# A change to a kernel

A Trainium2 kernel in raw Bass. Each change is traced through the code before it is run; then its result is given, and at the end why.

## The inputs

From the reference program:

~~~python
kernel_name = 'mk_seq_postln_d1_jaxref_r4_b9ac87'
~~~

The reference program's inputs, by name, type and shape:

~~~text
L0_attn_x: float32 [4, 1024, 256]
L0_attn_Wq: float32 [256, 256]
L0_attn_Wk: float32 [256, 256]
L0_attn_Wv: float32 [256, 512]
L0_attn_Wg: float32 [256, 512]
L0_attn_gk_w1: float32 [256, 16]
L0_attn_gk_w2: float32 [16, 256]
L0_attn_gk_b: float32 [256]
L0_attn_Wo: float32 [512, 256]
L0_attn_rms_w: float32 [128]
L0_ffn_w1_w: float32 [1024, 256]
L0_ffn_w1_s: float32 [1024]
L0_ffn_w2_w: float32 [1024, 256]
L0_ffn_w2_s: float32 [1024]
L0_ffn_h1_w: float32 [1024, 1024]
L0_ffn_h1_s: float32 [1024]
L0_ffn_h2_w: float32 [1024, 1024]
L0_ffn_h2_s: float32 [1024]
L0_ffn_w3_w: float32 [256, 1024]
L0_ffn_w3_s: float32 [256]
~~~

## The kernel

This version passes the check below. Parts that the changes do not touch are left out, as marked.

~~~python
import numpy as np
import concourse.bass as bass
from concourse import mybir
from contextlib import ExitStack
F32 = mybir.dt.float32
F32R = mybir.dt.float32r
I32 = mybir.dt.int32
ALU = mybir.AluOpType
ACT = mybir.ActivationFunctionType
AX = mybir.AxisListType.X
P = 128
B, T, D = 4, 1024, 256
H, HK, HV = 4, 64, 128
LR = 16
DV = H * HV
C = 128
NT = T // C
TOK = B * C
KC = D // P
HP = H // 2
G = HP * B
LEVELS = 7
HID = 1024
MC = HID // P
EPS = 1e-5
GATE_NORM = 16.0
NQ = HP * 8
NL = HP * 7
NG = 15
N123 = 2 * KC * HID + MC * D
NH = MC * HID
LOOKS = 4
NCHECK = NT * LOOKS
CW = (N123 + 2 * NH) // NCHECK
def level_masks():
    m = np.zeros((P, LEVELS, 64), np.float32)
    for l in range(LEVELS):
        s = 1 << l
        for col in range(64):
            block = col // s
            m[2 * s * block:2 * s * block + s, l, col] = 1.0
    return m
def build(nc, x, xT, w_attn, w_o, gk1, gk2, gk_b, rms_w, w123, wh1, wh2, s_in, w3_s, consts, level_mask, out):
    ctx = ExitStack()
    with ctx:
        def sem(name):
            return ctx.enter_context(nc.semaphore(name))
        def sb_in(scope):
            return lambda name, shape, dt=F32: scope.enter_context(nc.sbuf_tensor(name, shape, dt))
        sb = sb_in(ctx)
        ps = ctx.enter_context(nc.psum_tensor("ps", [P, 8, 512], F32))
        bank_g = [0, 1, 2]
        bank_x = 3
        bank_o = [4, 5]
# ... lines 55 to 57 left out
        def x1_tile(t):
            return x1[:, bass.ds(t * (B * D), B * D)]
        def x1_row(t, b):
            return x1[:, bass.ds(t * (B * D) + b * D, D)]
# ... lines 62 to 66 left out
        flag_i = sb("flag_i", [P, 1], I32)
# ... lines 68 to 77 left out
        rrms = small[:, 96:112]
        flag_p = small[:, 112:113]
        flag_f = small[:, 113:114]
        unequal = small[:, 120:120 + NCHECK]
# ... lines 82 to 111 left out
        rounded = a_("rounded", [P, CW], F32R)
        stage = a_("stage", [P, 2, CW])
        wo_hi = a_("wo_hi", [P, H, D], F32R)
        wo_lo = a_("wo_lo", [P, H, D], F32R)
        og = a_("og", [P, B, DV])
# ... lines 117 to 124 left out
        def total(l):
            n = C >> l
            if l == 0:
                return decay[:, :, :]
            flat = tot[:, :, :].rearrange("p g c -> p (g c)")
            return flat[:, tot_at[l]:tot_at[l] + G * n].rearrange("p (g n) -> p g n", g=G)
# ... lines 131 to 147 left out
        dw = nc.dram_tensor("dw", [P, N123 + 2 * NH], F32, kind="Internal").ap()
        consts_in = sem("consts_in")
        gates_in = sem("gates_in")
        wqk_in = sem("wqk_in")
        wrest_in = sem("wrest_in")
        copied = sem("copied")
        w123_in = sem("w123_in")
        wh1_in = sem("wh1_in")
        wh2_in = sem("wh2_in")
        stage_in = [sem("stage_in0"), sem("stage_in1")]
        rounded_done = sem("rounded_done")
        checked = sem("checked")
        flag_done = sem("flag_done")
# ... lines 161 to 191 left out
        og_ready = sem("og_ready")
# ... lines 193 to 201 left out
        rrms_done = sem("rrms_done")
# ... lines 203 to 205 left out
        flag_local = sem("flag_local")
        flag_all = sem("flag_all")
# ... lines 208 to 228 left out
        def wait_alone(eng, semaphore, value):
            eng.wait_ge(semaphore, value)
            eng.sem_inc(passed[eng.engine], 1)
        def g_vg(t, j):
            return t * NG + (7 + j)
        def g_next(t, j):
            return t * NG + (15 + j)
        @block.sync
        def _(sp):
# ... lines 238 to 246 left out
            sp.dma_start(rms[:], rms_w.partition_broadcast(P)).then_inc(consts_in, 16)
            sp.dma_start(w3s[:], w3_s.partition_broadcast(P)).then_inc(consts_in, 16)
            sp.dma_start(scales[:], s_in).then_inc(consts_in, 16)
            sp.dma_start(dw[:, 0:N123], w123).then_inc(copied, 16)
            sp.dma_start(dw[:, N123:N123 + NH], wh1).then_inc(copied, 16)
            sp.dma_start(dw[:, N123 + NH:], wh2).then_inc(copied, 16)
            sp.wait_ge(copied, 48)
            sp.dma_start(w123r[:].bitcast(F32), dw[:, 0:N123]).then_inc(w123_in, 16)
            def stage_piece(t, i, free=True):
                if free:
                    sp.wait_ge(checked, t * LOOKS + i - 1)
                sp.dma_start(stage[:, i % 2, :], dw[:, bass.ds(t * LOOKS * CW + i * CW, CW)]).then_inc(stage_in[i % 2], 16)
            def tile_loads(t, more_x=True, first=False):
                stage_piece(t, 0, free=not first)
                stage_piece(t, 1, free=not first)
                if more_x:
                    sp.wait_ge(x_split, t + 1)
                    sp.dma_start(xs[:], xT[bass.ds(t + 1, 1)].rearrange("o p c n -> (o p) c n")).then_inc(x_in, 16)
                if not first:
                    sp.wait_ge(y_out, t * B)
                sp.dma_start(xtok[:], x[:, bass.ds(t * C, C), :].rearrange("b p d -> p b d")).then_inc(xtok_in, 16)
                stage_piece(t, 2)
                stage_piece(t, 3)
            tile_loads(0, first=True)
            with sp.Fori(1, NT - 1) as t:
                tile_loads(t)
            tile_loads(NT - 1, more_x=False)
            sp.wait_ge(g_done, g_vg(NT - 1, 8))
            sp.wait_ge(lev_out, NT * NL)
            sp.dma_start(wh1r[:].bitcast(F32), dw[:, N123:N123 + NH].rearrange("p (c n) -> p c n", c=MC)).then_inc(wh1_in, 16)
            sp.wait_ge(o_done, NT * B)
            sp.dma_start(wh2r[:].bitcast(F32), dw[:, N123 + NH:].rearrange("p (c n) -> p c n", c=MC)).then_inc(wh2_in, 16)
            with sp.Fori(0, NT) as t:
                sp.wait_ge(y2_ready, t + 1)
# ... lines 281 to 284 left out
        def _(pe):
            def split_product(dst, pairs):
                n = 3 * len(pairs)
                i = 0
                for w_hi, w_lo, x_h, x_l in pairs:
                    for a, b in ((w_hi, x_h), (w_hi, x_l), (w_lo, x_h)):
                        last = nc.tensor.matmul(dst, a, b, start=i == 0, stop=i == n - 1)
                        i += 1
                return last
            def feature_group(n, j, t_is_first=False):
                if not (t_is_first and j < 3):
                    pe.wait_ge(g_out, n - 2)
# ... lines 297 to 310 left out
                last.then_inc(g_done, 1)
            def token_group(t, j):
                pe.wait_ge(g_out, g_vg(t, j) - 2)
                b = j % B
                off = 2 * D if j < B else 4 * D
                last = split_product(ps[:, bank_g[(7 + j) % 3], :], [
                    (x_hi[:, c, b * C:(b + 1) * C], x_lo[:, c, b * C:(b + 1) * C],
                     wa_hi[:, c, off:off + DV], wa_lo[:, c, off:off + DV]) for c in range(KC)])
                last.then_inc(g_done, 1)
            def level(t, l, first=False):
                s = 1 << l
                for hp in range(HP):
                    pe.wait_ge(q_ready, t * NQ + HP * l + hp + 1)
                    if l == 0:
                        pe.wait_ge(g_out, t * NG + 7)
                        if not first:
                            pe.wait_ge(st_out, t * B - 1 + hp)
                    else:
                        pe.wait_ge(k_ready, t * NL + HP * (l - 1) + hp + 1)
                        pe.wait_ge(lev_out, t * NL + HP * (l - 1) + hp + 1)
                    for b in range(B):
                        g = hp * B + b
                        right = q2[:, g, :, :].rearrange("p h (n s) -> p h n s", s=2 * s)[:, :, :, s:2 * s]
                        last = nc.tensor.matmul(ps[:, bank_s[hp], b * C:(b + 1) * C], k[:, g, :], right,
                                                start=True, stop=True)
                    last.then_inc(lev_done, 1)
            def diag(t):
                pe.wait_ge(qk_ready, t + 1)
                for g in range(G):
                    last = nc.tensor.matmul(ps[:, bank_x, 2 * g:2 * g + 2], qk[:, g, :], select,
                                            start=True, stop=True)
                last.then_inc(diag_done, 1)
            def transpose_o(t, b):
                if b == 0:
                    pe.wait_ge(diag_out, t + 2)
                else:
                    pe.wait_ge(ogt_lo_out, t * B + b)
                pe.wait_ge(og_ready, t * B + b + 1)
                for h in range(H):
                    last = nc.tensor.transpose(ps[:, bank_x, h * P:(h + 1) * P],
                                               og[:, b, h * P:(h + 1) * P], ident)
                last.then_inc(ogt_done, 1)
            def project_o(t, b):
                pe.wait_ge(ogt_lo_out, t * B + b + 1)
                if b >= 2:
                    pe.wait_ge(y_out, t * B + b - 1)
                split_product(ps[:, bank_o[b % 2], 0:D], [
                    (ogt_hi[:, h, :], ogt_lo[:, h, :], wo_hi[:, h, :], wo_lo[:, h, :])
                    for h in range(H)]).then_inc(wo_done, 1)
# ... lines 360 to 397 left out
            def transpose_x1(src):
                for c in range(KC):
                    for b in range(B):
                        last = nc.tensor.transpose(ps[:, 6 + c, b * C:(b + 1) * C], src(b, c), ident)
                    last.then_inc(tp_done, 1)
            def tile(t, first=False, last=False):
                if first:
                    pe.wait_ge(w_split, 2)
                    pe.wait_ge(consts_in, 5 * 16)
                token_group(t, 0)
                level(t, 0, first)
                diag(t)
                level(t, 1)
                if not first:
                    transpose_o(t - 1, 0)
                token_group(t, 1)
                for b in range(3):
                    level(t, 2 + b)
                    if not first:
                        project_o(t - 1, b)
                        transpose_o(t - 1, b + 1)
                    token_group(t, 2 + b)
                level(t, 5)
                if not first:
                    project_o(t - 1, 3)
                token_group(t, 5)
                level(t, 6)
                token_group(t, 6)
                token_group(t, 7)
                if last:
                    pe.wait_ge(lev_out, NT * NL)
                    transpose_x1(lambda b, c: x1[:, b * D + c * P:b * D + (c + 1) * P])
                    for b in range(B):
                        attend(t, b, first)
                    return
                transpose_k(t)
                nxt = lambda j: feature_group(g_next(t, j), j)
                attend(t, 0, first)
                pe.wait_ge(x_split, t + 2)
                nxt(0)
                new_state(t, 0)
                attend(t, 1, first)
                nxt(1)
                nxt(2)
                new_state(t, 1)
                attend(t, 2, first)
                nxt(3)
                new_state(t, 2)
                attend(t, 3, first)
                nxt(4)
                new_state(t, 3)
                nxt(5)
                nxt(6)
# ... lines 451 to 463 left out
            def ffn(exact):
# ... lines 465 to 474 left out
                def last_heads(b):
                    pe.wait_ge(og_ready, (NT - 1) * B + b + 1)
                    if b == 0:
                        pe.wait_ge(o_out, NT * B)
# ... lines 479 to 484 left out
                def last_project(b):
                    pe.wait_ge(ogt_lo_out, (NT - 1) * B + b + 1)
                    if b:
                        pe.wait_ge(y_out, (NT - 1) * B + b)
                    split_product(ps[:, bank_o[1], 0:D], [
                        (ogt_hi[:, h, :], ogt_lo[:, h, :], wo_hi[:, h, :], wo_lo[:, h, :])
                        for h in range(H)]).then_inc(wo_done, 1)
                def ffn_tile(t, first=False, last=False):
                    for m in range(MC):
                        if m >= 3:
                            pe.wait_ge(ha_ready, t * MC + m - 2)
                        elif first and m == 0:
                            pe.wait_ge(g_out, NT * NG)
                            pe.wait_ge(diag_out, NT)
                            pe.wait_ge(ogt_lo_out, (NT - 1) * B)
                        elif m < 2 and not first:
                            pe.wait_ge(gelu_done, t * 2 * MC - 2 + 2 * m)
                        def ready(c):
                            if m == 0:
                                pe.wait_ge(tp_lo, t * KC + c + 1)
                        bank = pair_1[m % 3]
                        product(ps[:, bank, :], w1r, x1t_hi, x1t_lo, m, ready)
                        product(ps[:, bank + 1, :], w2r, x1t_hi, x1t_lo, m,
                                lambda c: None).then_inc(f1_done, 1)
                        if first and 2 <= m < 6:
                            last_project(m - 2)
                        if first and 1 <= m < 5:
                            last_heads(m - 1)
                    if first:
                        pe.wait_ge(wh1_in, 16)
                    for m in range(MC):
                        if m < 4:
                            pe.wait_ge(ha_ready, t * MC + MC - 1 + m // 2)
                        else:
                            pe.wait_ge(gelu_done, t * 2 * MC + m - 3)
                        def ready(c):
                            if m == 0:
                                pe.wait_ge(lo_ready, t * 3 * MC + c + 1)
                        product(ps[:, m % 4, :], wh1r, ha_hi, ha_lo, m, ready).then_inc(f23_done, 1)
                    if first:
                        pe.wait_ge(wh2_in, 16)
                    for m in range(MC):
                        pe.wait_ge(gelu_done, t * 2 * MC + MC + m - 3)
                        def ready(c):
                            if m == 0:
                                pe.wait_ge(lo_ready, t * 3 * MC + MC + c + 1)
                        product(ps[:, m % 4, :], wh2r, hb_hi, hb_lo, m, ready).then_inc(f23_done, 1)
                    if not last:
                        pe.wait_ge(xcur_ready, t + 1)
                        transpose_x1(lambda b, c: xcur[:, b, c * P:(c + 1) * P])
                    if first:
                        pe.wait_ge(y_out, NT * B)
                    for b in range(B):
                        if not (first and b < 2):
                            pe.wait_ge(f4_out, t * B + b - 1)
                        i = 0
                        for c in range(MC):
                            if b == 0:
                                pe.wait_ge(lo_ready, t * 3 * MC + 2 * MC + c + 1)
                            for half in (ha_hi, ha_lo):
                                mm = nc.tensor.matmul(
                                    ps[:, 4 + b % 2, 0:D], as_is(half[:, c, b * C:(b + 1) * C]),
                                    as_is(w3r[:, c, :]), start=i == 0, stop=i == 2 * MC - 1)
                                i += 1
                        mm.then_inc(f4_done, 1)
# ... lines 550 to 553 left out
            pe.wait_ge(w123_in, 16)
            pe.wait_ge(flag_done, 1)
            odd_weights = pe.value_load(flag_i[0:1, 0:1], min_val=0, max_val=1)
            with pe.If(odd_weights == 0):
# ... lines 558 to 561 left out
        def _(act):
            chain = [0]
            def evacuate(n, j, dst, func, **kw):
                act.wait_ge(g_done, n + 1)
                nc.scalar.activation(dst, ps[0:dst.shape[0], bank_g[j % 3], :], func, **kw).then_inc(g_out, 1)
            def half(hp):
                return slice(hp * B, (hp + 1) * B)
            def feature_out(n, j, t=None):
                if j == 0:
                    if t is not None:
                        act.wait_ge(x1_done, t)
                    evacuate(n, j, r_sb, ACT.Copy)
                elif j < 3:
                    evacuate(n, j, gl[:, half(j - 1), :].rearrange("p b c -> p (b c)"), ACT.Identity,
                             bias=gkb_sb[:, j - 1:j])
                elif j < 5:
                    evacuate(n, j, q[:, half(j - 3), :].rearrange("p b c -> p (b c)"), ACT.Copy,
                             scale=HK ** -0.5)
                else:
                    evacuate(n, j, k[:, half(j - 5), :].rearrange("p b c -> p (b c)"), ACT.Copy)
            def softplus(t, n, first=False):
                act.preload_act_table_set("natural_log_exp_and_others")
                act.wait_ge(g_out, n)
                if not first:
                    act.wait_ge(diag_done, t)
                nc.scalar.activation(ex[:], gl[:], ACT.Abs).then_inc(act_chain, 1)
                act.wait_ge(act_chain, t * 2 + 1)
                nc.scalar.activation(ex[:], ex[:], ACT.Exp, scale=-1.0).then_inc(act_chain, 1)
                act.wait_ge(act_chain, t * 2 + 2)
                nc.scalar.activation(ex[:], ex[:], ACT.Ln, bias=1.0).then_inc(ln_g, 1)
            def decays(t):
                act.wait_ge(neg_g, t + 1)
                nc.scalar.activation(decay[:], ex[:], ACT.Exp, scale=1.0 / GATE_NORM).then_inc(decay_ready, 1)
            def hi_o(t, b):
                act.wait_ge(ogt_done, t * B + b + 1)
                nc.scalar.activation(ogt_hi[:].rearrange("p h c -> p (h c)"), ps[:, bank_x, :],
                                     ACT.Copy).then_inc(ogt_hi_out, 1)
            def v_out(t, b):
                evacuate(g_vg(t, b), 7 + b, v[:, b, :], ACT.Copy)
            def gate_out(t, b):
                evacuate(g_vg(t, 4 + b), 11 + b, gate[:, b, :], ACT.Silu)
            def square(t, b):
                act.wait_ge(o_done, t * B + b + 1)
                if b:
                    act.wait_ge(o_out, t * B + b)
                nc.scalar.activation(sq[:], ps[:, bank_o[b % 2], :], ACT.Square).then_inc(sq_done, 1)
            def x1_hi(t):
                for c in range(KC):
                    act.wait_ge(tp_done, t * KC + c + 1)
                    nc.scalar.activation(x1t_hi[:, c, :], ps[:, 6 + c, :], ACT.Copy).then_inc(tp_hi, 1)
            def root_heads(t):
                act.wait_ge(rms_in, t + 1)
                nc.scalar.activation(sroot, smean, ACT.Sqrt).then_inc(rms_root, 1)
            def tile(t, first=False, last=False):
                v_out(t, 0)
                if not first:
                    root_heads(t - 1)
                    hi_o(t - 1, 0)
                for b in range(1, 4):
                    v_out(t, b)
                    if not first:
                        hi_o(t - 1, b)
                for b in range(4):
                    gate_out(t, b)
                if not first:
                    act.wait_ge(ln_in, t)
                    nc.scalar.activation(sdev, vare, ACT.Sqrt).then_inc(ln_root, 1)
                if last:
                    x1_hi(0)
                    for b in range(B):
                        square(t, b)
                    return
                for hp in range(HP):
                    act.wait_ge(kt_done, t * HP + hp + 1)
                    nc.scalar.activation(kt[:, half(hp), :].rearrange("p b c -> p (b c)"),
                                         ps[:, bank_s[hp], :], ACT.Copy).then_inc(kt_out, 1)
                nxt = lambda j: feature_out(g_next(t, j), j, None if first else t)
                square(t, 0)
                nxt(0)
                square(t, 1)
                nxt(1)
                nxt(2)
                softplus(t + 1, g_next(t, 3))
                square(t, 2)
                nxt(3)
                decays(t + 1)
                square(t, 3)
                nxt(4)
                nxt(5)
                nxt(6)
            act.wait_ge(gates_in, 3 * 16)
            for j in range(3):
                feature_out(j, j)
            softplus(0, 3, first=True)
            for j in range(3, 7):
                feature_out(j, j)
# ... lines 658 to 662 left out
            def hi_part(t, m):
                act.wait_ge(ha_ready, t * MC + m + 1)
                nc.scalar.activation(ha_hi[:, m, :], hf[:, m % 2, :], ACT.Copy).then_inc(hi1_ready, 1)
            def gelu(t, layer, m):
                j = layer * MC + m
                act.wait_ge(f23_done, t * 2 * MC + (j - MC) + 1)
                act.wait_ge(lo_ready, t * 3 * MC + j - 1)
                nc.scalar.activation(hf[:, m % 2, :], ps[:, m % 4, :], ACT.Gelu,
                                     scale=scales[:, layer + 1, m:m + 1]).then_inc(gelu_done, 1)
            def last_heads_hi(b):
                act.wait_ge(ogt_done, (NT - 1) * B + b + 1)
                nc.scalar.activation(ogt_hi[:].rearrange("p h c -> p (h c)"), ps[:, bank_o[0], :],
                                     ACT.Copy).then_inc(ogt_hi_out, 1)
            def root_y2(n):
                act.wait_ge(ln2_in, n)
                nc.scalar.activation(sdev, vare, ACT.Sqrt).then_inc(ln2_root, 1)
            def ffn_tile(t, first=False, last=False):
                for m in range(MC):
                    act.wait_ge(f1_done, t * MC + m + 1)
                    if not (first and m < 2):
                        act.wait_ge(ha_ready, t * MC + m - 1)
                    nc.scalar.activation(sil[:, m % 2, :], ps[:, pair_1[m % 3], :], ACT.Silu,
                                         scale=scales[:, 0, m:m + 1]).then_inc(sil_done, 1)
                    if m:
                        hi_part(t, m - 1)
                    if first and 2 <= m < 6:
                        last_heads_hi(m - 2)
                hi_part(t, MC - 1)
                if first:
                    act.wait_ge(ln_in, NT)
                    nc.scalar.activation(sdev, vare, ACT.Sqrt).then_inc(ln_root, 1)
                else:
                    root_y2(t)
                for m in range(MC):
                    gelu(t, 1, m)
                for m in range(MC):
                    gelu(t, 2, m)
                if not last:
                    x1_hi(t + 1)
# ... lines 702 to 708 left out
        def _(dve):
            def split_x(t):
                dve.wait_ge(x_in, t * 16 + 16)
                nc.vector.tensor_copy(x_hi[:], xs[:]).then_inc(xh_done, 1)
                dve.wait_ge(xh_done, t + 1)
                nc.vector.tensor_tensor(x_lo[:], xs[:], x_hi[:].bitcast(F32), ALU.subtract).then_inc(x_split, 1)
            def start_q(t, hp, n_q):
# ... lines 716 to 721 left out
                op.then_inc(q_ready, 1)
            def level(t, l, first=False):
                s = 1 << l
                n = C // (2 * s)
                for hp in range(HP):
                    gs = slice(hp * B, (hp + 1) * B)
                    dve.wait_ge(lev_done, t * NL + HP * l + hp + 1)
                    dve.wait_ge(q_ready, t * NQ + HP * l + hp + 1)
                    if l or hp or not first:
                        dve.wait_ge(lev_out, t * NL + HP * l + hp)
                    if l == 1:
                        dve.wait_ge(diag_out, t + 1)
                    if l:
                        dve.wait_ge(tot_ready, t * LEVELS + l)
                    for par in range(2):
                        rows = slice(par * HK, (par + 1) * HK)
                        left = total(l)[rows, gs].rearrange("p g (n two) -> p g n two", two=2)[:, :, :, 0:1]
                        right = q2[rows, gs, par, :].rearrange("p g (n s) -> p g n s", s=2 * s)[:, :, :, s:2 * s]
                        op = nc.vector.tensor_tensor(right, right, left.to_broadcast([HK, B, n, s]), ALU.mult)
                    op.then_inc(q_ready, 1)
                    dst = att[:, gs, :, :].rearrange("p g h (n s) -> p (g h) n s", s=2 * s)[:, :, :, s:2 * s]
                    src = ps[:, bank_s[hp], :].rearrange("p (g n s) -> p g n s", n=n, s=s)
                    msk = masks[:, l, :].bitcast(I32).rearrange("p (o n s) -> p o n s", o=1, s=s)
                    nc.vector.copy_predicated(dst, msk.to_broadcast([P, 2 * B, n, s]), src).then_inc(lev_out, 1)
            def diagonal(t):
                dve.wait_ge(lev_out, t * NL + HP)
                wait_alone(dve, diag_done, t + 1)
                src = ps[:, bank_x, 0:2 * G].rearrange("p (g o) -> p g o", o=1)
                msk = ident.bitcast(I32).rearrange("p (o c) -> p o c", o=1)
                nc.vector.copy_predicated(att[:].rearrange("p g h c -> p (g h) c"),
                                          msk.to_broadcast([P, 2 * G, C]),
                                          src.to_broadcast([P, 2 * G, C])).then_inc(diag_out, 1)
            def normed_heads(t):
                dve.wait_ge(rms_root, t + 1)
                nc.vector.reciprocal(rrms, sroot).then_inc(rrms_done, 1)
                dve.wait_ge(rrms_done, t + 1)
                for b in range(B):
                    o_h = og[:, b, :].rearrange("p (h n) -> p h n", h=H)
                    sc = rrms[:, b * H:(b + 1) * H].rearrange("p (h o) -> p h o", o=1)
                    nc.vector.tensor_tensor(o_h, o_h, sc.to_broadcast([P, H, HV]), ALU.mult).then_inc(og_ready, 1)
            def lo_o(t, b):
                dve.wait_ge(ogt_hi_out, t * B + b + 1)
                nc.vector.tensor_tensor(ogt_lo[:].rearrange("p h c -> p (h c)"), ps[:, bank_x, :],
                                        ogt_hi[:].bitcast(F32).rearrange("p h c -> p (h c)"),
                                        ALU.subtract).then_inc(ogt_lo_out, 1)
            def residual(t, b, bank=None):
                if b == 0:
                    dve.wait_ge(xtok_in, t * 16 + 16)
                dve.wait_ge(wo_done, t * B + b + 1)
                bank = bank_o[b % 2] if bank is None else bank
                nc.vector.tensor_tensor(y[:, b, :], ps[:, bank, 0:D], xtok[:, b, :],
                                        ALU.add).then_inc(y_out, 1)
                dve.wait_ge(y_out, t * B + b + 1)
                nc.vector.bn_stats(stats[:, b, :], y[:, b, :]).then_inc(st_stats, 1)
                wait_alone(dve, st_stats, t * B + b + 1)
                nc.vector.bn_aggr(mv[:, b, :], stats[:, b, :]).then_inc(st_aggr, 1)
            def var_eps(n_aggr, done):
                dve.wait_ge(st_aggr, n_aggr)
                nc.vector.tensor_scalar(vare, mv[:, :, 1:2].rearrange("p b o -> p (b o)"), EPS, None,
                                        ALU.add).then_inc(done, 1)
            def norm_rows(src, dst, n_root, root, last_sem, n_rstd):
                dve.wait_ge(root, n_root)
                nc.vector.reciprocal(rstd, sdev).then_inc(rstd_done, 1)
                dve.wait_ge(rstd_done, n_rstd)
                for b in range(B):
                    op = nc.vector.tensor_scalar(dst(b), src(b), mv[:, b, 0:1], rstd[:, b:b + 1],
                                                 ALU.subtract, ALU.mult)
                op.then_inc(last_sem, 1)
            def finish_x1(t):
                norm_rows(lambda b: y[:, b, :], lambda b: x1_row(t, b), t + 1, ln_root, x1_done, t + 1)
            def neg_gate(t):
                dve.wait_ge(ln_g, t + 1)
                nc.vector.scalar_tensor_tensor(ex[:], gl[:], 0.0, ex[:], ALU.min, ALU.subtract).then_inc(neg_g, 1)
            def heads_out(t, b):
                dve.wait_ge(gw_ready, t * B + b + 1)
                dve.wait_ge(sq_done, t * B + b + 1)
                nc.vector.tensor_tensor(og[:, b, :], ps[:, bank_o[b % 2], :], gate[:, b, :], ALU.mult)
                nc.vector.tensor_reduce(ssum[:, b * H:(b + 1) * H], sq[:].rearrange("p (h n) -> p h n", h=H),
                                        AX, ALU.add).then_inc(o_out, 1)
            def state_out(t, b):
                dve.wait_ge(st_done, t * B + b + 1)
# ... lines 803 to 813 left out
            def head_means(t):
                dve.wait_ge(o_out, t * B + B)
                nc.vector.tensor_scalar(smean, ssum, 1.0 / HV, EPS, ALU.mult, ALU.add).then_inc(rms_in, 1)
            def x1_lo(t):
                for c in range(KC):
                    dve.wait_ge(tp_hi, t * KC + c + 1)
                    nc.vector.tensor_tensor(x1t_lo[:, c, :], ps[:, 6 + c, :], x1t_hi[:, c, :].bitcast(F32),
                                            ALU.subtract).then_inc(tp_lo, 1)
            def look(t, i):
                dve.wait_ge(rounded_done, t * LOOKS + i + 1)
                nc.vector.scalar_tensor_tensor(rounded[:].bitcast(F32), stage[:, i % 2, :], 1.0,
                                               rounded[:].bitcast(F32), ALU.mult, ALU.not_equal,
                                               accum_out=unequal[:, bass.ds(t * LOOKS + i, 1)]).then_inc(checked, 1)
            def tile(t, first=False, last=False):
                level(t, 0, first)
                if not first:
                    normed_heads(t - 1)
                diagonal(t)
                level(t, 1)
                if not first:
                    lo_o(t - 1, 0)
                for b in range(3):
                    level(t, 2 + b)
                    if not first:
                        residual(t - 1, b)
                        lo_o(t - 1, b + 1)
                level(t, 5)
                look(t, 0)
                if not first:
                    residual(t - 1, 3)
                    var_eps(t * B, ln_in)
                level(t, 6)
                if not last:
                    dve.wait_ge(g_done, g_vg(t, 8))
                    split_x(t + 1)
                if not first:
                    finish_x1(t - 1)
                if last:
                    x1_lo(0)
                    for b in range(B):
                        heads_out(t, b)
                        if b + 1 < LOOKS:
                            look(t, b + 1)
                    head_means(t)
                    return
                heads_out(t, 0)
                state_out(t, 0)
                look(t, 1)
                heads_out(t, 1)
                state_out(t, 1)
                neg_gate(t + 1)
                look(t, 2)
                heads_out(t, 2)
                state_out(t, 2)
                dve.wait_ge(o_done, t * B + B)
                start_q(t + 1, 0, g_next(t, 4))
                state_out(t, 3)
                start_q(t + 1, 1, g_next(t, 5))
                heads_out(t, 3)
                head_means(t)
                look(t, 3)
# ... lines 875 to 897 left out
            tile(0, first=True)
            with dve.Fori(1, NT - 1) as t:
                tile(t)
            tile(NT - 1, last=True)
            dve.wait_ge(checked, NCHECK)
            nc.vector.tensor_reduce(flag_p, unequal, AX, ALU.max).then_inc(flag_local, 1)
            dve.wait_ge(flag_all, 1)
            nc.vector.tensor_scalar(flag_i[:], flag_f, 0.0, None, ALU.is_gt).then_inc(flag_done, 1)
            def lo_part(t, layer, m):
                dst = (ha_lo, hb_lo, ha_lo)[layer]
                hi = (ha_hi, hb_hi, ha_hi)[layer]
                if layer == 0:
                    dve.wait_ge(hi1_ready, t * MC + m + 1)
                else:
                    n = t * 2 * MC + (layer - 1) * MC + m + 1
                    dve.wait_ge(gelu_done, n)
                    nc.vector.tensor_copy(hi[:, m, :], hf[:, m % 2, :]).then_inc(hi23_ready, 1)
                    dve.wait_ge(hi23_ready, n)
                nc.vector.tensor_tensor(dst[:, m, :], hf[:, m % 2, :], hi[:, m, :].bitcast(F32),
                                        ALU.subtract).then_inc(lo_ready, 1)
            def last_heads_lo(b):
                dve.wait_ge(ogt_hi_out, (NT - 1) * B + b + 1)
                nc.vector.tensor_tensor(ogt_lo[:].rearrange("p h c -> p (h c)"), ps[:, bank_o[0], :],
                                        ogt_hi[:].bitcast(F32).rearrange("p h c -> p (h c)"),
                                        ALU.subtract).then_inc(ogt_lo_out, 1)
            def norm_y2(t):
                norm_rows(lambda b: xcur[:, b, :], lambda b: x1_row(t, b), t + 1, ln2_root, y2_ready, t + (NT + 1))
            def ffn_tile(t, first=False, last=False):
                for m in range(MC):
                    dve.wait_ge(sil_done, t * MC + m + 1)
                    if m >= 2 or not first:
                        dve.wait_ge(lo_ready, t * 3 * MC + m - 1)
                    nc.vector.scalar_tensor_tensor(hf[:, m % 2, :], ps[:, pair_1[m % 3] + 1, :],
                                                   scales[:, 1, m:m + 1], sil[:, m % 2, :], ALU.mult,
                                                   ALU.mult).then_inc(ha_ready, 1)
                    if m:
                        lo_part(t, 0, m - 1)
                    if first and m == 0:
                        normed_heads(NT - 1)
                    if first and 3 <= m < 7:
                        residual(NT - 1, m - 3, bank_o[1])
                    if first and 2 <= m < 6:
                        last_heads_lo(m - 2)
                lo_part(t, 0, MC - 1)
                if first:
                    var_eps(NT * B, ln_in)
                    finish_x1(NT - 1)
                    dve.wait_ge(x1_done, NT)
                else:
                    norm_y2(t - 1)
                for layer in (1, 2):
                    for m in range(MC):
                        lo_part(t, layer, m)
                if not last:
                    x1_lo(t + 1)
                for b in range(B):
                    dve.wait_ge(f4_done, t * B + b + 1)
                    nc.vector.tensor_tensor(xcur[:, b, :], ps[:, 4 + b % 2, 0:D], w3s[:], ALU.mult).then_inc(f4_out, 1)
                    dve.wait_ge(f4_out, t * B + b + 1)
                    nc.vector.tensor_tensor(xcur[:, b, :], xcur[:, b, :], x1_row(t, b), ALU.add).then_inc(res2, 1)
                    dve.wait_ge(res2, t * B + b + 1)
                    nc.vector.bn_stats(stats[:, b, :], xcur[:, b, :]).then_inc(st_stats, 1)
                    wait_alone(dve, st_stats, t * B + (NT * B + b + 1))
                    nc.vector.bn_aggr(mv[:, b, :], stats[:, b, :]).then_inc(st_aggr, 1)
                var_eps(t * B + (NT * B + B), ln2_in)
# ... lines 963 to 968 left out
        def _(pool):
            nc.gpsimd.memset(gk1_hi[:].bitcast(F32), 0.0)
            nc.gpsimd.memset(gk1_lo[:].bitcast(F32), 0.0).then_inc(zeroed, 1)
            nc.gpsimd.memset(q2[:], 0.0).then_inc(zeroed, 1)
            nc.gpsimd.memset(att[:], 0.0).then_inc(zeroed, 1)
            nc.gpsimd.memset(state[:], 0.0).then_inc(zeroed, 1)
            pool.wait_ge(consts_in, 5 * 16)
            def totals(t, l):
                if l == 1:
                    pool.wait_ge(decay_ready, t + 1)
                else:
                    pool.wait_ge(tot_ready, t * LEVELS + (l - 1))
                pairs = total(l - 1).rearrange("p g (n two) -> p g n two", two=2)
                dst = total(l).rearrange("p g (n o) -> p g n o", o=1)
                nc.gpsimd.tensor_tensor(dst, pairs[:, :, :, 0:1], pairs[:, :, :, 1:2],
                                        ALU.mult).then_inc(tot_ready, 1)
            def level(t, l):
                s = 1 << l
                n = C // (2 * s)
                right = total(l).rearrange("p g (n two) -> p g n two", two=2)[:, :, :, 1:2]
                left = k[:].rearrange("p g (n s) -> p g n s", s=2 * s)[:, :, :, 0:s]
                for hp in range(HP):
                    gs = slice(hp * B, (hp + 1) * B)
                    pool.wait_ge(lev_done, t * NL + HP * l + hp + 1)
                    if l:
                        pool.wait_ge(k_ready, t * NL + HP * (l - 1) + hp + 1)
                        pool.wait_ge(tot_ready, t * LEVELS + l)
                    else:
                        pool.wait_ge(qk_ready, t + 1)
                    nc.gpsimd.tensor_tensor(left[:, gs], left[:, gs], right[:, gs].to_broadcast([P, B, n, s]),
                                            ALU.mult).then_inc(k_ready, 1)
            def round_piece(t, i, free=True):
                wait_alone(pool, stage_in[i % 2], t * (LOOKS // 2 * 16) + (i // 2 + 1) * 16)
                if free:
                    wait_alone(pool, checked, t * LOOKS + i)
                nc.gpsimd.tensor_copy(rounded[:], stage[:, i % 2, :]).then_inc(rounded_done, 1)
            def tile(t, first=False, last=False):
                totals(t, 1)
                pool.wait_ge(g_out, t * NG + 7)
                pool.wait_ge(decay_ready, t + 1)
                nc.gpsimd.tensor_tensor(qk[:], q[:], k[:], ALU.mult).then_inc(qk_ready, 1)
                for l in range(LEVELS - last):
                    level(t, l)
                    if l + 2 <= LEVELS - last:
                        totals(t, l + 2)
                    if l == 4:
                        round_piece(t, 0, free=not first)
                for b in range(B):
                    pool.wait_ge(g_out, g_vg(t, 4 + b) + 1)
                    g_h = gate[:, b, :].rearrange("p (h n) -> p h n", h=H)
                    w_h = rms[:].rearrange("p (o n) -> p o n", o=1)
                    nc.gpsimd.tensor_tensor(g_h, g_h, w_h.to_broadcast([P, H, HV]), ALU.mult).then_inc(gw_ready, 1)
                for i in range(1, LOOKS):
                    round_piece(t, i)
            tile(0, first=True)
            with pool.Fori(1, NT - 1) as t:
                tile(t)
            tile(NT - 1, last=True)
            pool.wait_ge(flag_local, 1)
            nc.gpsimd.partition_all_reduce(flag_f, flag_p, P, bass.bass_isa.ReduceOp.max).then_inc(flag_all, 1)
            def copy_x1(t):
                nc.gpsimd.tensor_copy(xcur[:].rearrange("p b d -> p (b d)"), x1_tile(t)).then_inc(xcur_ready, 1)
            wait_alone(pool, x1_done, 2)
            copy_x1(1)
            with pool.Fori(2, NT) as t:
                wait_alone(pool, y2_ready, t - 1)
                copy_x1(t)
_OUTS = [((B, T, D), "float32")]
def kernel(**inputs):
# ... lines 1038 to 1040 left out
    def rows(w, chunks):
        return w.reshape(chunks, P, -1).transpose(1, 0, 2)
# ... lines 1043 to 1069 left out
    for name, v in sent.items():
        v = np.ascontiguousarray(v)
        arrays[f"in_{name}"] = v
        args.append(nc.dram_tensor(f"in_{name}", v.shape, mybir.dt.from_np(v.dtype), kind="ExternalInput").ap())
    for i, (shape, dtype) in enumerate(_OUTS):
        args.append(nc.dram_tensor(f"out_{i}", shape, mybir.dt.from_np(np.dtype(dtype)), kind="ExternalOutput").ap())
# ... lines 1076 to 1079 left out
~~~

## The check

Each version is built for the chip and then run in the instruction-level simulator with its race detector on. The run must end, and the outputs must be finite and agree with the reference within bounds. A version can fail by a data race, a semaphore race, a deadlock, NaN or inf, wrong values, a read of memory that it has not written, or a refusal by the build. The simulator fills memory that was never written with NaN and refuses most reads of bytes that still belong to an earlier tile.

## Change 1, to the kernel above

~~~diff
--- before.py
+++ after.py
@@ -150,7 +150,8 @@
         gates_in = sem("gates_in")
         wqk_in = sem("wqk_in")
         wrest_in = sem("wrest_in")
-        copied = sem("copied")
+        w123_copied = sem("w123_copied")
+        wh_copied = sem("wh_copied")
         w123_in = sem("w123_in")
         wh1_in = sem("wh1_in")
         wh2_in = sem("wh2_in")
@@ -247,11 +248,11 @@
             sp.dma_start(rms[:], rms_w.partition_broadcast(P)).then_inc(consts_in, 16)
             sp.dma_start(w3s[:], w3_s.partition_broadcast(P)).then_inc(consts_in, 16)
             sp.dma_start(scales[:], s_in).then_inc(consts_in, 16)
-            sp.dma_start(dw[:, 0:N123], w123).then_inc(copied, 16)
-            sp.dma_start(dw[:, N123:N123 + NH], wh1).then_inc(copied, 16)
-            sp.dma_start(dw[:, N123 + NH:], wh2).then_inc(copied, 16)
-            sp.wait_ge(copied, 48)
+            sp.dma_start(dw[:, 0:N123], w123).then_inc(w123_copied, 16)
+            sp.wait_ge(w123_copied, 16)
             sp.dma_start(w123r[:].bitcast(F32), dw[:, 0:N123]).then_inc(w123_in, 16)
+            sp.dma_start(dw[:, N123:N123 + NH], wh1).then_inc(wh_copied, 16)
+            sp.dma_start(dw[:, N123 + NH:], wh2).then_inc(wh_copied, 16)
             def stage_piece(t, i, free=True):
                 if free:
                     sp.wait_ge(checked, t * LOOKS + i - 1)
@@ -268,6 +269,7 @@
                 stage_piece(t, 2)
                 stage_piece(t, 3)
             tile_loads(0, first=True)
+            sp.wait_ge(wh_copied, 32)
             with sp.Fori(1, NT - 1) as t:
                 tile_loads(t)
             tile_loads(NT - 1, more_x=False)
@@ -407,16 +409,18 @@
                 token_group(t, 0)
                 level(t, 0, first)
                 diag(t)
+                token_group(t, 1)
                 level(t, 1)
                 if not first:
                     transpose_o(t - 1, 0)
-                token_group(t, 1)
+                token_group(t, 2)
                 for b in range(3):
                     level(t, 2 + b)
                     if not first:
                         project_o(t - 1, b)
                         transpose_o(t - 1, b + 1)
-                    token_group(t, 2 + b)
+                    if b < 2:
+                        token_group(t, 3 + b)
                 level(t, 5)
                 if not first:
                     project_o(t - 1, 3)
@@ -612,16 +616,39 @@
             def root_heads(t):
                 act.wait_ge(rms_in, t + 1)
                 nc.scalar.activation(sroot, smean, ACT.Sqrt).then_inc(rms_root, 1)
+            def normed_heads(t):
+                act.wait_ge(rrms_done, t + 1)
+                for b in range(B):
+                    for h in range(H):
+                        o_h = og[:, b, h * HV:(h + 1) * HV]
+                        op = nc.scalar.activation(o_h, o_h, ACT.Copy, scale=rrms[:, b * H + h:b * H + h + 1])
+                    op.then_inc(og_ready, 1)
+            def round_piece(t, i, first=False):
+                act.wait_ge(stage_in[i % 2], t * (LOOKS // 2 * 16) + (i // 2 + 1) * 16)
+                if not first:
+                    act.wait_ge(checked, t * LOOKS + i)
+                nc.scalar.activation(rounded[:], stage[:, i % 2, :], ACT.Copy).then_inc(rounded_done, 1)
             def tile(t, first=False, last=False):
                 v_out(t, 0)
                 if not first:
                     root_heads(t - 1)
+                    normed_heads(t - 1)
+                v_out(t, 1)
+                if last:
+                    round_piece(t, 0)
+                if not first:
                     hi_o(t - 1, 0)
+                v_out(t, 2)
                 for b in range(1, 4):
-                    v_out(t, b)
                     if not first:
                         hi_o(t - 1, b)
-                for b in range(4):
+                    if b < 3:
+                        (v_out if b == 1 else gate_out)(t, 3 if b == 1 else 0)
+                    if last:
+                        round_piece(t, b)
+                if not last:
+                    round_piece(t, 0, first)
+                for b in range(1, 4):
                     gate_out(t, b)
                 if not first:
                     act.wait_ge(ln_in, t)
@@ -638,10 +665,12 @@
                 nxt = lambda j: feature_out(g_next(t, j), j, None if first else t)
                 square(t, 0)
                 nxt(0)
+                round_piece(t, 1)
                 square(t, 1)
                 nxt(1)
                 nxt(2)
                 softplus(t + 1, g_next(t, 3))
+                round_piece(t, 2)
                 square(t, 2)
                 nxt(3)
                 decays(t + 1)
@@ -649,6 +678,7 @@
                 nxt(4)
                 nxt(5)
                 nxt(6)
+                round_piece(t, 3)
             act.wait_ge(gates_in, 3 * 16)
             for j in range(3):
                 feature_out(j, j)
@@ -678,6 +708,8 @@
                 nc.scalar.activation(sdev, vare, ACT.Sqrt).then_inc(ln2_root, 1)
             def ffn_tile(t, first=False, last=False):
                 for m in range(MC):
+                    if first and 2 <= m < 6:
+                        last_heads_hi(m - 2)
                     act.wait_ge(f1_done, t * MC + m + 1)
                     if not (first and m < 2):
                         act.wait_ge(ha_ready, t * MC + m - 1)
@@ -685,8 +717,6 @@
                                          scale=scales[:, 0, m:m + 1]).then_inc(sil_done, 1)
                     if m:
                         hi_part(t, m - 1)
-                    if first and 2 <= m < 6:
-                        last_heads_hi(m - 2)
                 hi_part(t, MC - 1)
                 if first:
                     act.wait_ge(ln_in, NT)
@@ -751,9 +781,10 @@
                 nc.vector.copy_predicated(att[:].rearrange("p g h c -> p (g h) c"),
                                           msk.to_broadcast([P, 2 * G, C]),
                                           src.to_broadcast([P, 2 * G, C])).then_inc(diag_out, 1)
-            def normed_heads(t):
+            def inverse_roots(t):
                 dve.wait_ge(rms_root, t + 1)
                 nc.vector.reciprocal(rrms, sroot).then_inc(rrms_done, 1)
+            def normed_heads(t):
                 dve.wait_ge(rrms_done, t + 1)
                 for b in range(B):
                     o_h = og[:, b, :].rearrange("p (h n) -> p h n", h=H)
@@ -819,17 +850,24 @@
                     dve.wait_ge(tp_hi, t * KC + c + 1)
                     nc.vector.tensor_tensor(x1t_lo[:, c, :], ps[:, 6 + c, :], x1t_hi[:, c, :].bitcast(F32),
                                             ALU.subtract).then_inc(tp_lo, 1)
+            def flag():
+                dve.wait_ge(checked, NCHECK)
+                nc.vector.tensor_reduce(flag_p, unequal, AX, ALU.max).then_inc(flag_local, 1)
+                dve.wait_ge(flag_all, 1)
+                nc.vector.tensor_scalar(flag_i[:], flag_f, 0.0, None, ALU.is_gt).then_inc(flag_done, 1)
             def look(t, i):
                 dve.wait_ge(rounded_done, t * LOOKS + i + 1)
                 nc.vector.scalar_tensor_tensor(rounded[:].bitcast(F32), stage[:, i % 2, :], 1.0,
                                                rounded[:].bitcast(F32), ALU.mult, ALU.not_equal,
                                                accum_out=unequal[:, bass.ds(t * LOOKS + i, 1)]).then_inc(checked, 1)
             def tile(t, first=False, last=False):
+                if not first:
+                    inverse_roots(t - 1)
                 level(t, 0, first)
-                if not first:
-                    normed_heads(t - 1)
                 diagonal(t)
                 level(t, 1)
+                if last:
+                    look(t, 0)
                 if not first:
                     lo_o(t - 1, 0)
                 for b in range(3):
@@ -837,13 +875,18 @@
                     if not first:
                         residual(t - 1, b)
                         lo_o(t - 1, b + 1)
+                    if last:
+                        look(t, b + 1)
                 level(t, 5)
-                look(t, 0)
+                if not last:
+                    look(t, 0)
                 if not first:
                     residual(t - 1, 3)
                     var_eps(t * B, ln_in)
                 level(t, 6)
-                if not last:
+                if last:
+                    flag()
+                else:
                     dve.wait_ge(g_done, g_vg(t, 8))
                     split_x(t + 1)
                 if not first:
@@ -852,8 +895,6 @@
                     x1_lo(0)
                     for b in range(B):
                         heads_out(t, b)
-                        if b + 1 < LOOKS:
-                            look(t, b + 1)
                     head_means(t)
                     return
                 heads_out(t, 0)
@@ -899,10 +940,6 @@
             with dve.Fori(1, NT - 1) as t:
                 tile(t)
             tile(NT - 1, last=True)
-            dve.wait_ge(checked, NCHECK)
-            nc.vector.tensor_reduce(flag_p, unequal, AX, ALU.max).then_inc(flag_local, 1)
-            dve.wait_ge(flag_all, 1)
-            nc.vector.tensor_scalar(flag_i[:], flag_f, 0.0, None, ALU.is_gt).then_inc(flag_done, 1)
             def lo_part(t, layer, m):
                 dst = (ha_lo, hb_lo, ha_lo)[layer]
                 hi = (ha_hi, hb_hi, ha_hi)[layer]
@@ -924,6 +961,10 @@
                 norm_rows(lambda b: xcur[:, b, :], lambda b: x1_row(t, b), t + 1, ln2_root, y2_ready, t + (NT + 1))
             def ffn_tile(t, first=False, last=False):
                 for m in range(MC):
+                    if first and 3 <= m < 7:
+                        residual(NT - 1, m - 3, bank_o[1])
+                    if first and 2 <= m < 6:
+                        last_heads_lo(m - 2)
                     dve.wait_ge(sil_done, t * MC + m + 1)
                     if m >= 2 or not first:
                         dve.wait_ge(lo_ready, t * 3 * MC + m - 1)
@@ -933,11 +974,8 @@
                     if m:
                         lo_part(t, 0, m - 1)
                     if first and m == 0:
+                        inverse_roots(NT - 1)
                         normed_heads(NT - 1)
-                    if first and 3 <= m < 7:
-                        residual(NT - 1, m - 3, bank_o[1])
-                    if first and 2 <= m < 6:
-                        last_heads_lo(m - 2)
                 lo_part(t, 0, MC - 1)
                 if first:
                     var_eps(NT * B, ln_in)
@@ -997,12 +1035,7 @@
                         pool.wait_ge(qk_ready, t + 1)
                     nc.gpsimd.tensor_tensor(left[:, gs], left[:, gs], right[:, gs].to_broadcast([P, B, n, s]),
                                             ALU.mult).then_inc(k_ready, 1)
-            def round_piece(t, i, free=True):
-                wait_alone(pool, stage_in[i % 2], t * (LOOKS // 2 * 16) + (i // 2 + 1) * 16)
-                if free:
-                    wait_alone(pool, checked, t * LOOKS + i)
-                nc.gpsimd.tensor_copy(rounded[:], stage[:, i % 2, :]).then_inc(rounded_done, 1)
-            def tile(t, first=False, last=False):
+            def tile(t, last=False):
                 totals(t, 1)
                 pool.wait_ge(g_out, t * NG + 7)
                 pool.wait_ge(decay_ready, t + 1)
@@ -1011,21 +1044,17 @@
                     level(t, l)
                     if l + 2 <= LEVELS - last:
                         totals(t, l + 2)
-                    if l == 4:
-                        round_piece(t, 0, free=not first)
+                if last:
+                    pool.wait_ge(flag_local, 1)
+                    nc.gpsimd.partition_all_reduce(flag_f, flag_p, P, bass.bass_isa.ReduceOp.max).then_inc(flag_all, 1)
                 for b in range(B):
                     pool.wait_ge(g_out, g_vg(t, 4 + b) + 1)
                     g_h = gate[:, b, :].rearrange("p (h n) -> p h n", h=H)
                     w_h = rms[:].rearrange("p (o n) -> p o n", o=1)
                     nc.gpsimd.tensor_tensor(g_h, g_h, w_h.to_broadcast([P, H, HV]), ALU.mult).then_inc(gw_ready, 1)
-                for i in range(1, LOOKS):
-                    round_piece(t, i)
-            tile(0, first=True)
-            with pool.Fori(1, NT - 1) as t:
+            with pool.Fori(0, NT - 1) as t:
                 tile(t)
             tile(NT - 1, last=True)
-            pool.wait_ge(flag_local, 1)
-            nc.gpsimd.partition_all_reduce(flag_f, flag_p, P, bass.bass_isa.ReduceOp.max).then_inc(flag_all, 1)
             def copy_x1(t):
                 nc.gpsimd.tensor_copy(xcur[:].rearrange("p b d -> p (b d)"), x1_tile(t)).then_inc(xcur_ready, 1)
             wait_alone(pool, x1_done, 2)
~~~

### Trace

1. Hunks in order.
- Semaphores: `copied` becomes `w123_copied` and `wh_copied`.
- SP: the w123 copy is awaited alone; wh1/wh2 copies follow the `w123r` load; `wait_ge(wh_copied, 32)` sits after `tile_loads(0)`.
- PE tile: token groups 1 and 2 move earlier; groups 3 and 4 follow in the b loop.
- ACT: gains `normed_heads` (og, rrms, og_ready) and `round_piece` (stage, rounded, rounded_done); evacuation order changes; in the last tile the pieces come early.
- ACT ffn: `last_heads_hi` moves ahead of the silu.
- - DVE: `inverse_roots` is split off; `flag()` moves into the last tile; the last tile's look 0 goes behind level 1 and its looks 1 to 3 go into the level loop; the ffn residual and `last_heads_lo` move ahead.
- Pool: loses `round_piece`; the all-reduce moves into the last tile; the loop starts at 0.

2. Does tile 0 read unwritten `dw`? N123 = 4096 + 2048 = 6144, NH = 8192, total 22528, CW = 22528/32 = 704. Tile 0 reads columns 0..2815, inside w123, after `sp.wait_ge(w123_copied, 16)`. Tile 2 reads 5632..8447 and so reaches wh1, but `wait_ge(wh_copied, 32)` precedes tile 1. Both wh copies add 16, so 32 means both have landed; the Trainium skill's DMA page says that only the full count means landed data. Closed by that wait.

3. PE token groups: does any bank get overwritten early? `token_group(t, j)` waits `g_vg(t, j) - 2` = 15t+5+j, which is the evacuation of group n-3 in the same bank. At t=1: j=1 needs 21, j=2 needs 22 (all seven features out), j=3 needs 23 (v_out 0), j=4 needs 24 (v_out 1). The order 0..7 is unchanged, so g_done counts still match `n + 1`. The banks are protected by that wait.

4. ACT order against PE at t=1: v0, root_heads(0), normed_heads(0), v1, hi_o(0,0), v2, hi_o(0,1), v3, hi_o(0,2), gate 0, hi_o(0,3), piece 0, gates 1..3.
PE gives tg0, levels 0, diag, tg1, level 1, transpose 0, tg2, level 2, project 0, transpose 1, tg3, level 3, project 1, transpose 2, tg4, level 4, project 2, transpose 3, and later tg5..7.
Each ACT wait is met in the same sequence. Tile 0 evacuates v0..v3, gate 0, then gates 1..3, eight in all. No cycle in this part.

5. Does `normed_heads` on ACT see finished og and rrms? DVE `inverse_roots(t-1)` waits `rms_root, t`; ACT increments that in `root_heads`, after `rms_in`, which follows `o_out` = 4t. ACT then waits `rrms_done, t`. rrms of the earlier tile is overwritten only after ACT's later root, which ACT issues behind the old scaling. PE waits og_ready per b, and the op on the fourth head carries the increment. The operands are SBUF with a [P,1] scale, which the ScalarE page allows. Closed by `act.wait_ge(rrms_done, t + 1)`.

6. Middle-tile pieces, t=3. `round_piece(3,0)` waits `stage_in[0]` ≥ 3*32+16 = 112 and `checked` ≥ 12. SP loads piece (3,0) after checked ≥ 11, and piece (3,1) after checked ≥ 12.
Then SP waits `x_split` ≥ 4, given by `split_x(3)` in tile 2, and `y_out` ≥ 12 before pieces 2 and 3. The twelfth y_out is `residual(2,3)`, which DVE runs in tile 3 after `look(3,0)` and before `look(3,1)`. So the loads of pieces 2 and 3 follow a residual that depends only on look 0. This closes for middle tiles.

7. The last tile, t=7, has a different order. DVE: level 0, diagonal, level 1, `look(7,0)`, lo_o(6,0); b=0: level 2, residual(6,0), lo_o(6,1), `look(7,1)`; b=1: level 3, residual(6,1), lo_o(6,2), `look(7,2)`; b=2: level 4, residual(6,2), lo_o(6,3), `look(7,3)`; then level 5 and residual(6,3). Is piece 2 loaded before `look(7,2)` needs it?

SP's `tile_loads(7, more_x=False)` issues `stage_piece(t, 0)` and `stage_piece(t, 1)`, then, unchanged by the diff, `sp.wait_ge(y_out, t * B)` = 28, then xtok, then `stage_piece(t, 2)`.

8. y_out is incremented once per `residual(t, b)`. Residuals for tiles 0..5 give 24 by the end of tile 6 on DVE. In tile 7, residual(6,0) gives 25 and residual(6,1) gives 26. DVE then reaches `look(7,2)`: `dve.wait_ge(rounded_done, t * LOOKS + i + 1)` = 31.
ACT's `round_piece(7,2)` is to produce the 31st; it waits `stage_in[0]` ≥ 7*32 + 2*16 = 256. Count of stage_in[0]: pieces 0 and 2 of seven tiles give 224, piece (7,0) gives 240. The last 16 come from `stage_piece(7, 2)`, behind SP's wait for y_out ≥ 28.
The increments 27 and 28 are residual(6,2) and residual(6,3), both behind `look(7,2)` on DVE.

9. Could another engine raise y_out or fill the piece? The printed increments of y_out lie only in DVE's `residual`, and the loads into `stage` only in SP's `stage_piece`. SP runs its stream in order, and no branch skips the y_out wait for t=7. Hence SP waits on DVE, DVE on ACT and ACT on SP. The cycle needs no particular timing. The unchanged constant 28 was harmless before since the old last tile ran look 1 and later after residual(6,3).

10. Remaining places. `flag()` waits `checked, NCHECK` = 32 and then the Pool all-reduce, which Pool reaches after its own levels; it lies behind the stuck look. `og_ready` gets 28 increments from ACT and the last four from DVE in the ffn, ordered through `rms_root`; also later. The `rounded` reuse is held by `checked` on ACT. Nothing in steps 2 to 6 yields a certain fault before tile 7, though parts of start_q, state_out, attend and new_state are left out.

11. Weighing: the three-engine cycle in the last tile is certain on every schedule; nothing found precedes it. The forecast is that the run stops in tile 7 with SP, ACT and DVE waiting on each other.

Verdict before the run: it deadlocks (chance of passing: 3 in 100).

### Result

The version deadlocked.

~~~text
DeadlockException: Deadlock detected!
simulate(): machine quiescent with 6 timeline(s) still parked — deadlock:
  Core 0: SP waits for DVE, DVE waits for ACT, ACT waits for SP.
  The program has branches, so an instruction said to be still to come may never run.
  Core 0: SP is stuck at I-139 (DMACopy, kernel.py:268): y_out (Sem150) is 26 and must be >= 28. DVE I-5750 (TensorTensor, kernel.py:803) would add 1, but comes 11 instructions after I-5734, where DVE is stuck; 5 more instructions would add to it.
  Core 0: DVE is stuck at I-5734 (TensorScalarPtr, kernel.py:860): rounded_done (Sem111) is 30 and must be >= 31. ACT I-4640 (Activation, kernel.py:630) would add 1, but comes 1 instruction after I-4639, where ACT is stuck; 1 more instruction would add to it.
  Core 0: ACT is stuck at I-4639 (EventSemaphore, just before kernel.py:630): stage_in0 (Sem109) is 240 and must be >= 256. SP I-141 (DMACopy, kernel.py:259) would add 16, but comes 1 instruction after I-139, where SP is stuck.
  Core 0: PL is stuck at I-6701 (EventSemaphore, just before kernel.py:1036): lev_done (Sem131) is 108 and must be >= 109. PE I-1147 (Matmult, kernel.py:336) would add 1, but comes 4 instructions after I-1143, where PE is stuck; 3 more instructions would add to it.
  Core 0: PE is stuck at I-1143 (EventSemaphore, just before kernel.py:336): q_ready (Sem127) is 122 and must be >= 123. DVE I-5740 (TensorTensor, kernel.py:770) would add 1, but comes 4 instructions after I-5734, where DVE is stuck; 5 more instructions would add to it.
~~~

## Trying a fix

Steps 7 to 9 found it: SP holds at `y_out` 26 of 28, DVE at `rounded_done` 30 of 31, ACT at `stage_in0` 240 of 256. The repair must load pieces 2 and 3 before SP's `y_out` wait, which only `xtok` needs.

~~~diff
--- before.py
+++ after.py
@@ -264,9 +264,9 @@
                     sp.wait_ge(x_split, t + 1)
                     sp.dma_start(xs[:], xT[bass.ds(t + 1, 1)].rearrange("o p c n -> (o p) c n")).then_inc(x_in, 16)
+                stage_piece(t, 2)
+                stage_piece(t, 3)
                 if not first:
                     sp.wait_ge(y_out, t * B)
                 sp.dma_start(xtok[:], x[:, bass.ds(t * C, C), :].rearrange("b p d -> p b d")).then_inc(xtok_in, 16)
-                stage_piece(t, 2)
-                stage_piece(t, 3)
             tile_loads(0, first=True)
             sp.wait_ge(wh_copied, 32)
~~~

Pieces (7,2) and (7,3) now need only `checked` 29 and 30, which looks (7,0) and (7,1) supply, so the cycle opens. `xtok` still waits for its old readers and arrives for `residual(t, 0)`, which runs a tile later. The remaining risk is hidden: `flag()` now precedes `heads_out` of tile 7, so the feed-forward part, including Pool's `copy_x1`, may overwrite shared memory earlier. Its layout is left out; a pass seems more likely than not. Chance of passing: 70 in 100.

The patched version passed the check.

The passing run bears out the cycle and the forecast's opening of it; the patched version was not run on a chip. The patch cures the fault but in every tile, not just the last, issues the `xtok` load behind the waits of pieces 2 and 3, giving up its earlier place. The forecast's memory-sharing risk rested on left-out lines; no such fault showed. No other hunk was tested alone. The try's "must" is too strong: by the printed waits, `look(7, 2)` and `look(7, 3)` moved behind `residual(6, 3)` on DVE, together with `round_piece(7, 2)` moved behind `hi_o(6, 3)` on ACT, would open the cycle as well (not run). Moving the looks alone would not, since `residual(6, 3)` needs `hi_o(6, 3)`.

## Why change 1 failed

Waits on in-order streams may not close a circle: a load that a consumer needs cannot stand behind a wait that only work after that consumer can meet. The rule comes from the code and the message. In the passing kernel, looks 1 to 3 of the last tile ran after `residual(t - 1, 3)`, so SP's wait could be met first. The Trainium skill's debugging-hangs page lists unsatisfiable semaphore waits as a hang cause, so a chip would stall too (not run).

The trace in hindsight. The forecast was right, and steps 7 to 9 decided it. Step 10 is only partly closed, since state_out, start_q, attend and new_state are left out. The failing run reached tile 7 without an earlier fault being reported. It did not settle the `flag()` and all-reduce path behind the stuck look; the pass of the patched version covers that path, in the simulator only.

To carry over. When a consumer is moved earlier on one engine, list every wait that stands ahead of the work it needs on the other in-order streams, the DMA-issuing queue included, and check for each trip, the peeled ones in their own order, that none of them can be met only by work now placed behind the consumer.
